# Start-up sequence: input load order, opening masks, and the first group's trip of chosen rows through DRAM into picks

A Trainium2 kernel in raw Bass, reviewed for correctness before it was run.

## The reference

~~~python
import numpy as np
import jax
import jax.numpy as jnp
def _softmax(x, axis=-1):
    return jax.nn.softmax(x, axis=axis)
def _gelu(x):
    return jax.nn.gelu(x, approximate=True)
def _silu(x):
    return jax.nn.silu(x)
def _sigmoid(x):
    return jax.nn.sigmoid(x)
def _layernorm(x, axis=-1, eps=1e-05):
    m = jnp.mean(x, axis=axis, keepdims=True)
    v = jnp.var(x, axis=axis, keepdims=True)
    return (x - m) / jnp.sqrt(v + eps)
def _scatter_add(tgt, idx, src, axis=0):
    return tgt.at[idx].add(src)
def _segment_sum(src, seg, n):
    return jax.ops.segment_sum(src, seg, n)
kernel_name = 'mk_adj_preln_d1_adj_r2_c5be2c'
def setup_inputs(seed: int=0):
    np.random.seed(seed)
    _w = jnp.asarray
    def _rec_inputs():
        import jax
        import jax.numpy as jnp
        _gk = jax.random.key(seed)
        x = -0.0005146 + 1 * jax.random.normal(jax.random.fold_in(_gk, 1), (8, 1024, 128), jnp.float32)
        _w = (1.0 + jnp.arange(1024, dtype=jnp.float32)) ** (-0.5)
        _w = _w / _w.mean()
        _pij = jnp.clip(0.015625 * _w[:, None] * _w[None, :], 0.0, 1.0)
        _a = jax.random.uniform(jax.random.fold_in(_gk, 2), (8, 1024, 1024)) < _pij
        adj = _a.astype(jnp.int32)
        return (x, adj)
    x, adj = _rec_inputs()
    def _L0_gnn_setup():
        import jax, jax.numpy as jnp
        import numpy as np
        B, N, C, OUT, S = (4, 1024, 128, 128, 25)
        DENSITY = 0.008
        key = jax.random.key(seed)
        kA, kX, kW = jax.random.split(key, 3)
        A = jax.random.bernoulli(kA, DENSITY, (B, N, N)).astype(jnp.int32)
        X = jax.random.normal(kX, (B, N, C), dtype=jnp.float32)
        W = jax.random.normal(kW, (2 * C, OUT), dtype=jnp.float32) * np.float32(1.0 / np.sqrt(2 * C))
        b = jnp.zeros((OUT,), dtype=jnp.float32)
        return {'A': A, 'X': X, 'W': W, 'b': b}
    _L0_gnn_all = _L0_gnn_setup()
    _L0_gnn_in = {k: v for k, v in _L0_gnn_all.items() if k in ('W', 'b')}
    del _L0_gnn_all
    return {'x': x, 'adj': adj, 'L0_gnn_W': _L0_gnn_in['W'], 'L0_gnn_b': _L0_gnn_in['b']}
def reference(x, adj, L0_gnn_W, L0_gnn_b):
    import jax
    import jax.numpy as jnp
    def _L0_gnn_ref(A, X, W, b):
        import jax, jax.numpy as jnp
        import numpy as np
        B, N, C, OUT, S = (4, 1024, 128, 128, 25)
        DENSITY = 0.008
        mask = A != 0
        neg_inf = jnp.float32(-jnp.inf)
        pri = -jnp.arange(N, dtype=jnp.float32)
        scores = jnp.where(mask, pri, neg_inf)
        vals, idx = jax.lax.top_k(scores, S)
        valid = vals > neg_inf
        feats = jax.vmap(lambda x, i: x[i])(X, idx)
        feats = jnp.where(valid[..., None], feats, neg_inf)
        agg = feats.max(axis=2)
        degree = mask.sum(axis=-1)
        agg = jnp.where((degree <= S)[..., None], jnp.maximum(agg, 0.0), agg)
        h = jnp.concatenate([X, agg], axis=-1)
        out = jax.nn.relu(jnp.einsum('bnf,fo->bno', h, W) + b)
        return out
    h = jnp.maximum(_layernorm(x, axis=-1), 0.0)
    x = x + _L0_gnn_ref(adj, h, L0_gnn_W, L0_gnn_b)
    return x
_drawn_inputs = setup_inputs
def setup_inputs(seed=0):
    import zlib
    import numpy as np
    out = dict(_drawn_inputs(seed))
    spreads = {'L0_gnn_b': (0.0, 0.1)}
    factors = {}
    for name, (base, spread) in spreads.items():
        noise = np.random.default_rng([zlib.crc32(name.encode()), seed]).standard_normal(out[name].shape)
        drawn = base * np.exp(spread * noise) if base else spread * noise
        out[name] = jnp.asarray(drawn.astype(out[name].dtype))
    for name, factor in factors.items():
        out[name] = (out[name] * factor).astype(out[name].dtype)
    return out
~~~

## The kernel before

This version passed the check below.

~~~python
from contextlib import ExitStack
import concourse.bass as bass
from concourse import mybir
F32 = mybir.dt.float32
F16 = mybir.dt.float16
BF16 = mybir.dt.bfloat16
I32 = mybir.dt.int32
U32 = mybir.dt.uint32
ALU = mybir.AluOpType
ACT = mybir.ActivationFunctionType
AX = mybir.AxisListType
P = 128
NEIGHBOURS = 25
BASE = 4
EPS = 1e-5
SCALE = 4096.0
BIG = 128.0
def build(nc, x, adj, W, b, out):
    B, N, C = x.shape
    K = N // P
    ROWS = 512
    Q = ROWS // P
    GROUPS = B * N // ROWS
    PER_BATCH = N // ROWS
    UNROLL = 2 * PER_BATCH
    ITERS = GROUPS // UNROLL
    PAIRS = K // 2
    HALF = K // 2
    PART = P // 4
    USES = BASE * PAIRS
    READ = USES - 2
    def spread_over(first, last):
        return [[k for k in range(K) if use == first + k * (last - first + 1) // K] for use in range(USES)]
    SELECT_WITH, RANK_WITH = spread_over(6, 13), spread_over(5, 11)
    LATE_EARLY, LATE_REST_USE, COUNT_USE, LATE_HOT_USES = 6, 4, 4, (7, 9)
    MASK_USES, RELU_USE = (5, 8, 10, 12), 13
    STATS_USES, MOMENTS_USE, GAIN_USE = (13, 14), 15, 5
    CHAINS, LINK = 4, 2
    SKEWS = 16 * (2 * CHAINS - 1)
    RING = 2 * K
    FIRST_RING = K + LATE_EARLY
    REST_AT, RANK_AT, LATE_AT = -LATE_EARLY, K - LATE_EARLY, 2 * K - LATE_EARLY
    TURNED = 16 * Q
    assert C == P and K == 8 and PER_BATCH == 2 and BASE == 4
    LANDED = 16 * K
    OUT_OF = 64.0
    adj_v = adj.rearrange("b (h p q) j -> (b h) p (q j)", p=P, q=Q)
    xres_v = x.rearrange("b (h p q) c -> (b h) p (q c)", p=P, q=Q)
    out_v = out.rearrange("b (h p q) c -> (b h) p (q c)", p=P, q=Q)
    x_v = x.rearrange("b (p k) c -> b p (k c)", k=K)
    kept = nc.dram_tensor("kept", [N, ROWS], BF16, kind="Internal").ap()
    kept_by_block = kept.rearrange("(k p) r -> k p r", p=P)
    kept_by_class = kept.rearrange("(p k) r -> p k r", k=K)
    with ExitStack() as ctx:
        def sb(name, shape, dt):
            return ctx.enter_context(nc.sbuf_tensor(name, shape, dt))
        def psum(name, shape, dt):
            return ctx.enter_context(nc.psum_tensor(name, shape, dt))
        def sem(name):
            return ctx.enter_context(nc.semaphore(name))
        ones = sb("ones", [P, P], BF16)
        eye = sb("eye", [P, P], BF16)
        eye32 = sb("eye32", [P, P], F32)
        upto = sb("upto", [P, P], BF16)
        rank_w = sb("rank_w", [P, P], BF16)
        select_w = sb("select_w", [P, P], BF16)
        rest_w = sb("rest_w", [P, P], BF16)
        numbers = sb("numbers", [P, 32], F32)
        numbers_i = sb("numbers_i", [P, 32], I32)
        half_w = sb("half_w", [P, P], BF16)
        half_ones = sb("half_ones", [P, P], BF16)
        late_bias = sb("late_bias", [P, K], F32)
        late_bias_i = sb("late_bias_i", [P, K], I32)
        bias_late = sb("bias_late", [P, 1], F32)
        bias_cut = sb("bias_cut", [P, 1], F32)
        bias_eps = sb("bias_eps", [P, 1], F32)
        bias_in = sb("bias_in", [3, C], F32)
        bias_part = sb("bias_part", [3, 3, C], BF16)
        bias_rest = sb("bias_rest", [3, 2, C], F32)
        bias_sum = sb("bias_sum", [3, 3, C], BF16)
        bias_parts = sb("bias_parts", [3, Q * C], BF16)
        w_in = sb("w_in", [P, 2, C], F32)
        w_scaled = sb("w_scaled", [P, 2, C], F32)
        adj_in = sb("adj_in", [P, 2, Q * N], I32)
        mask = sb("mask", [P, Q, N], BF16)
        mask_t = sb("mask_t", [P, K, ROWS], BF16)
        chosen = sb("chosen", [P, K, ROWS], BF16)
        picks = sb("picks", [P, K, ROWS], BF16)
        rank = sb("rank", [P, 2, K, ROWS], BF16)
        late = sb("late", [P, K, ROWS], BF16)
        late_skew = sb("late_skew", [P, K, ROWS], BF16)
        late_rank = sb("late_rank", [P, K, ROWS], BF16)
        late_most = sb("late_most", [P, 1], F32)
        late_other = sb("late_other", [1, CHAINS], F32)
        late_rounds = sb("late_rounds", [P, 2], I32)
        hot = sb("hot", [P, 3, K, ROWS], F16)
        late_hot = sb("late_hot", [P, K, ROWS], F16)
        x_in = sb("x_in", [P, K, C], F32)
        stats = sb("stats", [P, K, 6], F32)
        moments = sb("moments", [P, K, 2], F32)
        held = sb("held", [P, 4], F32)
        spread = sb("spread", [P, K], F32)
        gain = sb("gain", [P, K], F32)
        h32 = sb("h32", [P, K, C], F32)
        h_hi = sb("h_hi", [P, 2, K, C], F16)
        h_lo = sb("h_lo", [P, 2, K, C], F16)
        hi_skew = sb("hi_skew", [P, 2, K, C], F16)
        lo_skew = sb("lo_skew", [P, 2, K, C], F16)
        h_t = sb("h_t", [P, 2, PER_BATCH, Q, P], F32)
        best = sb("best", [P, 2, 2, 2, ROWS], F32)
        agg_t = sb("agg_t", [P, ROWS], F32)
        xres = sb("xres", [P, 2, Q * C], F32)
        picked = [psum(f"picked{s}", [P, 2, ROWS], F32) for s in range(2)]
        ring = [psum(f"ring{s}", [P, ROWS], F32) for s in range(2)]
        side = psum("side", [P, ROWS], F32)
        final = psum("final", [P, ROWS], F32)
        adj_first = [sem(f"adj_first{q}") for q in range(Q)]
        adj_loaded = [sem(f"adj_loaded{s}") for s in range(2)]
        xres_loaded = [sem(f"xres_loaded{s}") for s in range(2)]
        stored = [sem(f"stored{s}") for s in range(2)]
        x_loaded = sem("x_loaded")
        weights_loaded = sem("weights_loaded")
        bias_step = sem("bias_step")
        basics_made = sem("basics_made")
        consts_made = sem("consts_made")
        mask_made = sem("mask_made")
        mask_turned = sem("mask_turned")
        ring_written = sem("ring_written")
        place_written = sem("place_written")
        chosen_made = sem("chosen_made")
        chosen_stored = sem("chosen_stored")
        picks_loaded = sem("picks_loaded")
        ring_read = sem("ring_read")
        late_made = sem("late_made")
        late_skewed = sem("late_skewed")
        h_skewed = sem("h_skewed")
        count_written = sem("count_written")
        late_reduced = sem("late_reduced")
        rounds_known = sem("rounds_known")
        hot_made = sem("hot_made")
        picked_written = sem("picked_written")
        picked_copied = sem("picked_copied")
        picked_read = sem("picked_read")
        late_hot_made = [sem(f"late_hot_made{s}") for s in range(2)]
        late_written = [sem(f"late_written{s}") for s in range(2)]
        late_read = [sem(f"late_read{s}") for s in range(2)]
        fold_step = sem("fold_step")
        agg_made = sem("agg_made")
        final_written = sem("final_written")
        result_made = sem("result_made")
        stats_made = sem("stats_made")
        moments_made = sem("moments_made")
        spread_made = sem("spread_made")
        gain_made = sem("gain_made")
        centred = sem("centred")
        normed_made = sem("normed_made")
        h_made = sem("h_made")
        lo_made = sem("lo_made")
        h_written = sem("h_written")
        h_turned = sem("h_turned")
        block = ctx.enter_context(nc.Block())
        def over_groups(eng, step):
            with eng.Fori(0, ITERS - 1) as it:
                for u in range(UNROLL):
                    step(it, u)
            for u in range(UNROLL):
                step(ITERS - 1, u)
        def g_of(it, u):
            return it * UNROLL + u
        def batch_of(it, u):
            return it * (UNROLL // PER_BATCH) + u // PER_BATCH
        def at_end(it, u, ahead):
            return isinstance(it, int) and it * UNROLL + u + ahead >= GROUPS
        def ring_of(it, u):
            return (it * UNROLL + u) * RING + FIRST_RING
        @block.sync
        def _(sp):
            def load_adj(g, slot):
                sp.dma_start(adj_in[:, slot, :], adj_v[g]).then_inc(adj_loaded[slot], 16)
            def load_xres(g, slot):
                sp.dma_start(xres[:, slot, :], xres_v[g]).then_inc(xres_loaded[slot], 16)
            def load_x(batch):
                sp.dma_start(x_in[:, :, :].rearrange("p k c -> p (k c)"), x_v[batch]).then_inc(x_loaded, 16)
            def skew(dst, src, signal):
                for r in range(CHAINS):
                    turn = LINK * r
                    sp.dma_start(dst[r::CHAINS, turn:K, :], src[r::CHAINS, 0:K - turn, :]).then_inc(signal, 16)
                    if r:
                        sp.dma_start(dst[r::CHAINS, 0:turn, :], src[r::CHAINS, K - turn:K, :]).then_inc(signal, 16)
            def skew_late(g):
                sp.wait_ge(late_made, PAIRS * (g + 1))
                skew(late_skew, late, late_skewed)
            def skew_h(batch, slot):
                sp.wait_ge(h_made, 2 * batch + 2)
                skew(hi_skew[:, slot], h_hi[:, slot], h_skewed)
                sp.wait_ge(lo_made, batch + 1)
                skew(lo_skew[:, slot], h_lo[:, slot], h_skewed)
            masks_due = sp.alloc_register("sp_masks_due")
            sp.reg_mov(masks_due, 0)
            def turn_masks():
                sp.reg_add(masks_due, masks_due, Q)
                for q in range(Q):
                    sp.wait_ge(mask_made, q + 1)
                    if q == 0:
                        sp.wait_ge(mask_made, masks_due)
                    sp.dma_start_transpose(mask_t[:, :, q * P:(q + 1) * P], mask[:, q, :]).then_inc(mask_turned, 16)
            chosen_due = sp.alloc_register("sp_chosen_due")
            stored_due = sp.alloc_register("sp_stored_due")
            picks_due = sp.alloc_register("sp_picks_due")
            for due in (chosen_due, stored_due, picks_due):
                sp.reg_mov(due, 0)
            def store_chosen(first):
                for k in range(K):
                    sp.reg_add(chosen_due, chosen_due, 1)
                    if k == 0 and not first:
                        sp.wait_ge(picks_loaded, picks_due)
                    sp.wait_ge(chosen_made, chosen_due)
                    sp.dma_start(kept_by_block[k], chosen[:, k, :]).then_inc(chosen_stored, 16)
            def load_picks(ranked):
                sp.reg_add(stored_due, stored_due, LANDED)
                sp.reg_add(picks_due, picks_due, 16)
                if ranked is not None:
                    sp.wait_ge(ring_read, ranked)
                sp.wait_ge(chosen_stored, stored_due)
                sp.dma_start(picks[:, :, :], kept_by_class).then_inc(picks_loaded, 16)
            load_x(0)
            for q in range(Q):
                sp.dma_start(adj_in[:, 0, q * N:(q + 1) * N], adj_v[0][:, q * N:(q + 1) * N]).then_inc(adj_first[q], 16)
            load_adj(1, 1)
            sp.dma_start(w_in[:, :, :], W.rearrange("(s p) n -> p s n", p=P)).then_inc(weights_loaded, 16)
            for i in range(3):
                sp.dma_start(bias_in[i:i + 1, :], b.rearrange("(a n) -> a n", a=1)).then_inc(weights_loaded, 16)
            load_xres(0, 0)
            load_xres(1, 1)
            sp.reg_add(masks_due, masks_due, Q)
            for q in range(Q):
                sp.wait_ge(mask_made, q + 1)
                sp.dma_start_transpose(mask_t[:, :, q * P:(q + 1) * P], mask[:, q, :]).then_inc(mask_turned, 16)
            load_adj(2, 0)
            store_chosen(True)
            load_picks(None)
            turn_masks()
            load_adj(3, 1)
            skew_h(0, 0)
            skew_late(0)
            store_chosen(False)
            load_picks(K)
            turn_masks()
            def step(it, u):
                g = g_of(it, u)
                if not at_end(it, u, 4):
                    load_adj(g + 4, u % 2)
                if u % PER_BATCH == 0 and not at_end(it, u, PER_BATCH):
                    sp.wait_ge(normed_made, batch_of(it, u) + 1)
                    load_x(batch_of(it, u) + 1)
                if not at_end(it, u, 2):
                    store_chosen(False)
                    load_picks(ring_of(it, u) + RANK_AT + K)
                if not at_end(it, u, 1):
                    skew_late(g + 1)
                    if u % PER_BATCH == PER_BATCH - 1:
                        skew_h(batch_of(it, u + 1), ((u + 1) // PER_BATCH) % 2)
                if not at_end(it, u, 3):
                    turn_masks()
                sp.wait_ge(result_made, g + 2)
                sp.dma_start(out_v[g], xres[:, u % 2, :]).then_inc(stored[u % 2], 16)
                sp.wait_ge(stored[u % 2], 16 * (it * (UNROLL // 2) + u // 2 + 1))
                if not at_end(it, u, 2):
                    load_xres(g + 2, u % 2)
            over_groups(sp, step)
        @block.gpsimd
        def _(pool):
            nc.gpsimd.memset(ones[:, :], 1.0).then_inc(basics_made, 1)
            nc.gpsimd.memset(eye32[:, :], 1.0).then_inc(basics_made, 1)
            nc.gpsimd.iota(numbers_i[:, :], pattern=[[1, 32]], base=0, channel_multiplier=0).then_inc(basics_made, 1)
            nc.gpsimd.iota(late_bias_i[:, :], pattern=[[0, CHAINS], [P, LINK]], base=1, channel_multiplier=1).then_inc(basics_made, 1)
            nc.gpsimd.memset(half_ones[:, :], 0.5).then_inc(basics_made, 1)
            nc.gpsimd.memset(bias_cut[:, :], NEIGHBOURS + 0.5 - OUT_OF).then_inc(basics_made, 1)
            nc.gpsimd.memset(bias_eps[:, :], EPS).then_inc(basics_made, 1)
            nc.gpsimd.memset(bias_late[:, :], -(BASE + 0.5)).then_inc(basics_made, 1)
            pool.wait_ge(basics_made, 8)
            line = dict(pattern=[[1, P]], channel_multiplier=-1, fill=0.0)
            nc.gpsimd.affine_select(out=eye[:, :], in_=ones[:, :], compare_op=ALU.is_equal, base=0, **line).then_inc(basics_made, 1)
            nc.gpsimd.affine_select(out=upto[:, :], in_=ones[:, :], compare_op=ALU.is_ge, base=0, **line).then_inc(basics_made, 1)
            nc.gpsimd.affine_select(out=eye32[:, :], in_=eye32[:, :], compare_op=ALU.is_equal, base=0, **line).then_inc(basics_made, 1)
            def low_part(batch, slot):
                pool.wait_ge(h_made, 2 * batch + 2)
                nc.gpsimd.tensor_tensor(h_lo[:, slot, :, :], h32[:, :, :], h_hi[:, slot, :, :], ALU.subtract).then_inc(lo_made, 1)
            def normalize(batch):
                pool.wait_ge(gain_made, 2 * batch + 2)
                if isinstance(batch, int) and batch == 0:
                    pool.wait_ge(mask_made, Q)
                mean = moments[:, :, 0:1].to_broadcast([P, K, C])
                nc.gpsimd.tensor_tensor(h32[:, :, :], x_in[:, :, :], mean, ALU.subtract).then_inc(centred, 1)
                pool.wait_ge(centred, batch + 1)
                scale = gain[:, :].unsqueeze(2).to_broadcast([P, K, C])
                nc.gpsimd.tensor_tensor(h32[:, :, :], h32[:, :, :], scale, ALU.mult).then_inc(normed_made, 1)
            normalize(0)
            def step(it, u):
                g = g_of(it, u)
                if not at_end(it, u, 1):
                    if u % PER_BATCH == PER_BATCH - 1:
                        normalize(batch_of(it, u + 1))
                        low_part(batch_of(it, u + 1), ((u + 1) // PER_BATCH) % 2)
            over_groups(pool, step)
        @block.scalar
        def _(act):
            act.wait_ge(basics_made, 8)
            def await_masks(slot):
                act.reg_add(turned_due, turned_due, TURNED)
                act.reg_add(adj_due[slot], adj_due[slot], 16)
                act.wait_ge(mask_turned, TURNED)
                act.wait_ge(mask_turned, turned_due)
                act.wait_ge(adj_loaded[slot], adj_due[slot])
            def make_masks(slot, quarters):
                if 0 in quarters:
                    await_masks(slot)
                for q in quarters:
                    counts = adj_in[:, slot, q * N:(q + 1) * N].bitcast(U32)
                    nc.scalar.activation(mask[:, q, :], counts, ACT.Sign).then_inc(mask_made, 1)
            def stage(at, k, dst, bias):
                act.wait_ge(ring_written, at + k + 1)
                nc.scalar.activation(dst[:, k, :], ring[k % 2][:, :], ACT.Relu, bias=bias).then_inc(ring_read, 1)
            def choose(g, k):
                if k == 0 and not (isinstance(g, int) and g == 0):
                    act.wait_ge(chosen_stored, LANDED * g)
                act.wait_ge(place_written, g * K + k + 1)
                nc.scalar.activation(chosen[:, k, :], side[:, :], ACT.Sign, bias=bias_cut[:, 0:1], scale=-1.0).then_inc(chosen_made, 1)
            def find_late(p, s, ranked):
                act.wait_ge(ring_read, ranked)
                nc.scalar.activation(late[:, 2 * p:2 * p + 2, :], rank[:, s, 2 * p:2 * p + 2, :], ACT.Sign,
                                     bias=bias_late[:, 0:1]).then_inc(late_made, 1)
            def spreads(batch):
                act.wait_ge(moments_made, K * batch + K)
                nc.scalar.activation(spread[:, :], moments[:, :, 1], ACT.Sqrt, bias=bias_eps[:, 0:1]).then_inc(spread_made, 1)
            def relu_parts(batch, slot):
                act.wait_ge(normed_made, batch + 1)
                nc.scalar.activation(h_hi[:, slot, :, :], h32[:, :, :], ACT.Relu).then_inc(h_made, 1)
                act.wait_ge(h_made, 2 * batch + 1)
                nc.scalar.activation(h32[:, :, :], h32[:, :, :], ACT.Relu).then_inc(h_made, 1)
            def turned_h(batch, slot):
                dst = h_t[:, slot, :, :, :].rearrange("c h q (a n) -> c n q h a", n=2)
                for n, bank in enumerate((side, final)):
                    act.wait_ge(h_written, 2 * batch + n + 1)
                    nc.scalar.copy(dst[:, n, :, :, :],
                                   bank[:, :].rearrange("c (q h a) -> c q h a", q=Q, h=PER_BATCH)).then_inc(h_turned, 1)
            def first_maxima(g, s, half):
                act.wait_ge(picked_written, g * USES + s + 1)
                nc.scalar.copy(best[:, half, s, :, :], picked[s][:, :, :]).then_inc(picked_copied, 1)
            turned_due = act.alloc_register("act_turned_due")
            adj_due = [act.alloc_register(f"act_adj_due{s}") for s in range(2)]
            for due in (turned_due, *adj_due):
                act.reg_mov(due, 0)
            spreads(0)
            for k in range(K):
                choose(0, k)
            make_masks(1, range(Q))
            turned_h(0, 0)
            act.wait_ge(consts_made, 3)
            for k in range(K):
                stage(0, k, rank[:, 0], late_bias[:, 0:1])
            find_late(0, 0, K)
            for s in range(2):
                first_maxima(0, s, 0)
            for p in range(1, PAIRS):
                find_late(p, 0, K)
            for k in range(K):
                choose(1, k)
            for k in range(LATE_EARLY):
                stage(K, k, late_rank, late_bias[:, k:k + 1])
            make_masks(0, range(Q))
            def step(it, u):
                g = g_of(it, u)
                at = ring_of(it, u)
                more = not at_end(it, u, 1)
                new_batch = more and u % PER_BATCH == PER_BATCH - 1
                batch, slot = batch_of(it, u + 1), ((u + 1) // PER_BATCH) % 2
                for use in range(PAIRS, USES):
                    if use == LATE_REST_USE:
                        for k in range(LATE_EARLY, K):
                            stage(at + REST_AT, k, late_rank, late_bias[:, k:k + 1])
                    for k in RANK_WITH[use] if more else []:
                        stage(at + RANK_AT, k, rank[:, (u + 1) % 2], late_bias[:, 0:1])
                    for k in SELECT_WITH[use] if not at_end(it, u, 2) else []:
                        choose(g + 2, k)
                    if use in MASK_USES and not at_end(it, u, 3):
                        make_masks((u + 1) % 2, [MASK_USES.index(use)])
                    if use == RELU_USE and new_batch:
                        relu_parts(batch, slot)
                if more:
                    for p in range(PAIRS):
                        find_late(p, (u + 1) % 2, at + RANK_AT + 2 * p + 2)
                if new_batch:
                    turned_h(batch, slot)
                if u % PER_BATCH == 0 and not at_end(it, u, PER_BATCH):
                    spreads(batch_of(it, u) + 1)
                if more:
                    for s in range(2):
                        first_maxima(g + 1, s, (u + 1) % 2)
                    act.wait_ge(fold_step, g + 1)
                    for k in range(LATE_EARLY):
                        stage(at + LATE_AT, k, late_rank, late_bias[:, k:k + 1])
            over_groups(act, step)
        @block.tensor
        def _(pe):
            def take(at):
                if not isinstance(at, int) or at >= 2:
                    pe.wait_ge(ring_read, at - 1)
            def accumulate(at, k, terms):
                take(at + k)
                for i, (w, m) in enumerate(terms):
                    last = nc.tensor.matmul(ring[k % 2][:, :], w[:, :], m, start=(i == 0), stop=(i == len(terms) - 1))
                last.then_inc(ring_written, 1)
            def place(g, k, counted):
                if k == 0:
                    pe.wait_ge(mask_turned, TURNED * (g + 1))
                    if counted is not None:
                        pe.wait_ge(late_reduced, counted)
                else:
                    pe.wait_ge(chosen_made, g * K + k)
                    nc.tensor.matmul(side[:, :], rest_w[:, :], mask_t[:, k - 1, :], start=False, stop=True, skip_group_check=True)
                nc.tensor.matmul(side[:, :], select_w[:, :], mask_t[:, k, :], start=(k == 0), stop=True,
                                 skip_group_check=True).then_inc(place_written, 1)
            def ranks(g, at, k):
                if k == 0:
                    pe.wait_ge(picks_loaded, 16 * (g + 1))
                accumulate(at, k, [(half_w, picks[:, k, :])])
            def late_ranks(g, at, k):
                if k == 0:
                    pe.wait_ge(late_skewed, SKEWS * (g + 1))
                terms = [(half_w, late_skew[:, k, :])]
                if k % LINK:
                    terms.append((half_ones, late_skew[:, k - 1, :]))
                accumulate(at, k, terms)
            def count(g):
                for i in range(LINK):
                    for c in range(CHAINS):
                        last = nc.tensor.matmul(side[c * PART:(c + 1) * PART, :], half_ones[:, 0:PART], late_skew[:, LINK * c + i, :],
                                                start=(i == 0), stop=(i == LINK - 1))
                last.then_inc(count_written, 1)
            def turn_h(batch, first):
                pe.wait_ge(h_made, 2 * batch + 2)
                for n, bank in enumerate((side, final)):
                    if n == 0:
                        pe.wait_ge(chosen_made, K if first else K * (2 * batch + 1))
                    elif not first:
                        pe.wait_ge(result_made, 2 * batch)
                    for j in range(4):
                        last = nc.tensor.transpose(bank[:, j * P:(j + 1) * P], h32[:, 4 * n + j, :], eye32[:, :])
                    last.then_inc(h_written, 1)
            def pick(dst, hi, lo, k, onehot, slot, start, stop):
                nc.tensor.matmul(dst, hi[:, slot, k, :], onehot, start=start, stop=False)
                return nc.tensor.matmul(dst, lo[:, slot, k, :], onehot, start=False, stop=stop)
            def pick_pair(g, use, slot):
                t, p = use // PAIRS, use % PAIRS
                if p == 0:
                    pe.wait_ge(hot_made, g * BASE + t + 1)
                if use in (2, 3):
                    pe.wait_ge(picked_copied, g * 2 + use - 1)
                if use > 3:
                    pe.wait_ge(picked_read, g * READ + use - 3)
                for j in range(2):
                    last = pick(picked[p % 2][:, j, :], h_hi, h_lo, 2 * p + j, hot[:, t % 3, 2 * p + j, :], slot, True, True)
                last.then_inc(picked_written, 1)
            def project(g, it, u, new_batch):
                slot = (u // PER_BATCH) % 2
                pe.wait_ge(result_made, g + 1)
                if u % PER_BATCH == 0:
                    pe.wait_ge(h_turned, 2 * batch_of(it, u) + 2)
                if new_batch:
                    pe.wait_ge(h_turned, 2 * batch_of(it, u + 1) + 2)
                part = u % PER_BATCH
                nc.tensor.matmul(final[:, :], ones[0:3, :], bias_parts[:, :], start=True, stop=False)
                for q in range(Q):
                    nc.tensor.matmul(final[:, q * C:(q + 1) * C], h_t[:, slot, part, q, :], w_scaled[:, 0, :],
                                     start=False, stop=False)
                pe.wait_ge(agg_made, g + 1)
                for q in range(Q):
                    last = nc.tensor.matmul(final[:, q * C:(q + 1) * C], agg_t[:, q * P:(q + 1) * P], w_scaled[:, 1, :],
                                            start=False, stop=(q == Q - 1))
                last.then_inc(final_written, 1)
            rounds_done = pe.alloc_register("pe_rounds_done")
            pe.reg_mov(rounds_done, 0)
            known_due = pe.alloc_register("pe_known_due")
            pe.reg_mov(known_due, 0)
            pe.wait_ge(basics_made, 11)
            pe.wait_ge(consts_made, 6)
            for k in range(K):
                place(0, k, None)
            turn_h(0, True)
            for k in range(K):
                ranks(0, 0, k)
            pe.wait_ge(lo_made, 1)
            for use in range(PAIRS):
                pick_pair(0, use, 0)
            pe.wait_ge(h_turned, 2)
            for k in range(K):
                place(1, k, None)
            for k in range(LATE_EARLY):
                late_ranks(0, K, k)
            pe.wait_ge(chosen_made, 2 * K)
            count(0)
            pe.wait_ge(consts_made, 11)
            def step(it, u):
                g = g_of(it, u)
                at = ring_of(it, u)
                more = not at_end(it, u, 1)
                slot = (u // PER_BATCH) % 2
                next_slot = ((u + 1) // PER_BATCH) % 2
                new_batch = more and u % PER_BATCH == PER_BATCH - 1
                done = pe.snap(rounds_done)
                for use in range(PAIRS, USES):
                    if use == USES - 1 and u % PER_BATCH == 0:
                        pe.wait_ge(h_skewed, 2 * SKEWS * (batch_of(it, u) + 1))
                    pick_pair(g, use, slot)
                    if use == LATE_REST_USE:
                        for k in range(LATE_EARLY, K):
                            late_ranks(g, at + REST_AT, k)
                    for k in RANK_WITH[use] if more else []:
                        ranks(g + 1, at + RANK_AT, k)
                    for k in SELECT_WITH[use] if not at_end(it, u, 2) else []:
                        place(g + 2, k, (CHAINS + 1) * g + 1)
                if new_batch:
                    turn_h(batch_of(it, u + 1), False)
                pe.reg_add(known_due, known_due, 1)
                pe.wait_ge(rounds_known, 1)
                pe.wait_ge(rounds_known, known_due)
                n = pe.value_load(late_rounds[0:1, u % 2:u % 2 + 1], min_val=1, max_val=NEIGHBOURS)
                with pe.Fori(0, n) as r:
                    for s in range(2):
                        pe.wait_ge(picked_read, (g + 1) * READ - 1 + s)
                        pe.wait_ge(late_hot_made[s], done + (r + (g + 1)))
                        pe.wait_ge(late_read[s], done + r + 1)
                        for j in range(2):
                            for i in range(LINK):
                                k = s * HALF + j * LINK + i
                                last = pick(picked[s][:, j, :], hi_skew, lo_skew, k, late_hot[:, k, :], slot, i == 0, i == LINK - 1)
                        last.then_inc(late_written[s], 1)
                pe.reg_add(rounds_done, rounds_done, n)
                if more:
                    done = pe.snap(rounds_done)
                    if new_batch:
                        pe.wait_ge(lo_made, batch_of(it, u + 1) + 1)
                    for use in (0, 1):
                        pe.wait_ge(late_read[use], done + 1)
                        pick_pair(g + 1, use, next_slot)
                if more:
                    late_ranks(g + 1, at + LATE_AT, 0)
                    late_ranks(g + 1, at + LATE_AT, 1)
                    pick_pair(g + 1, 2, next_slot)
                    late_ranks(g + 1, at + LATE_AT, 2)
                    pick_pair(g + 1, 3, next_slot)
                    late_ranks(g + 1, at + LATE_AT, 3)
                project(g, it, u, new_batch)
                if more:
                    for k in range(4, LATE_EARLY):
                        late_ranks(g + 1, at + LATE_AT, k)
                    if not at_end(it, u, 2):
                        pe.wait_ge(chosen_made, K * (g + 3))
                    count(g + 1)
            over_groups(pe, step)
        @block.vector
        def _(dve):
            def first_mask(q):
                dve.wait_ge(adj_first[q], 16)
                nc.vector.tensor_scalar(mask[:, q, :], adj_in[:, 0, q * N:(q + 1) * N], 0.0, None, ALU.not_equal).then_inc(mask_made, 1)
            def first_parts():
                dve.wait_ge(normed_made, 1)
                nc.vector.tensor_scalar(h_hi[:, 0, :, :], h32[:, :, :], 0.0, None, ALU.max).then_inc(h_made, 1)
                dve.wait_ge(h_made, 1)
                nc.vector.tensor_scalar(h32[:, :, :], h32[:, :, :], 0.0, None, ALU.max).then_inc(h_made, 1)
                dve.wait_ge(h_made, 2)
                nc.vector.tensor_tensor(h_lo[:, 0, :, :], h32[:, :, :], h_hi[:, 0, :, :], ALU.subtract).then_inc(lo_made, 1)
            def stats_of(batch, classes):
                dve.wait_ge(x_loaded, 16 * batch + 16)
                for k in classes:
                    nc.vector.bn_stats(stats[:, k, :], x_in[:, k, :]).then_inc(stats_made, 1)
            def moments_of(batch):
                dve.wait_ge(stats_made, K * (batch + 1))
                nc.vector.memset(held[:, 3:4], 0.0)
                for k in range(K):
                    nc.vector.bn_aggr(moments[:, k, :], stats[:, k, :]).then_inc(moments_made, 1)
            def make_gain(batch):
                dve.wait_ge(spread_made, batch + 1)
                nc.vector.reciprocal(gain[:, :], spread[:, :]).then_inc(gain_made, 1)
                dve.wait_ge(gain_made, 2 * batch + 1)
                nc.vector.tensor_scalar(gain[:, :], gain[:, :], SCALE, None, ALU.mult).then_inc(gain_made, 1)
            def make_hot(t, s):
                nc.vector.tensor_scalar(hot[:, (t - 1) % 3, :, :], rank[:, s, :, :], float(t), None,
                                        ALU.is_equal).then_inc(hot_made, 1)
            def count_rounds(g, s):
                dve.wait_ge(count_written, g + 1)
                nc.vector.tensor_reduce(late_most[:, :], side[:, :], AX.X, ALU.max).then_inc(late_reduced, 1)
                dve.wait_ge(late_reduced, (CHAINS + 1) * g + 1)
                for c in range(CHAINS):
                    nc.vector.tensor_scalar(late_other[:, c:c + 1], late_most[c * PART:c * PART + 1, :], LINK * P / 2, 1.0, ALU.add,
                                            ALU.max).then_inc(late_reduced, 1)
                dve.wait_ge(late_reduced, (CHAINS + 1) * (g + 1))
                nc.vector.tensor_reduce(late_rounds[0:1, s:s + 1], late_other[:, :], AX.X, ALU.max).then_inc(rounds_known, 1)
            def take_pair(g, use, half):
                s = use % 2
                if use < PAIRS:
                    dve.wait_ge(picked_copied, 2 * g + s + 1)
                dve.wait_ge(picked_written, g * USES + use + 1)
                nc.vector.tensor_tensor(best[:, half, s, :, :], picked[s][:, :, :], best[:, half, s, :, :],
                                        ALU.max).then_inc(picked_read, 1)
            def make_late_hot(i, which):
                part = slice(i * HALF, (i + 1) * HALF)
                nc.vector.tensor_scalar(late_hot[:, part, :], late_rank[:, part, :], which, None,
                                        ALU.is_equal).then_inc(late_hot_made[i], 1)
            def finish_group(g, s, loaded):
                dve.wait_ge(final_written, g + 1)
                dve.wait_ge(xres_loaded[s], loaded)
                nc.vector.scalar_tensor_tensor(out=xres[:, s, :], in0=final[:, :], scalar=0.0, in1=xres[:, s, :],
                                               op0=ALU.max, op1=ALU.add).then_inc(result_made, 1)
            rounds_done = dve.alloc_register("dve_rounds_done")
            dve.reg_mov(rounds_done, 0)
            for i, opened in enumerate((result_made, late_read[0], late_read[1])):
                nc.vector.memset(held[:, i:i + 1], 0.0).then_inc(opened, 1)
            stats_of(0, range(K))
            moments_of(0)
            first_mask(0)
            make_gain(0)
            for q in range(1, Q):
                first_mask(q)
            dve.wait_ge(basics_made, 11)
            nc.vector.tensor_copy(numbers[:, :], numbers_i[:, :]).then_inc(consts_made, 1)
            nc.vector.scalar_tensor_tensor(out=rank_w[:, :], in0=eye[:, :], scalar=BIG, in1=upto[:, :], op0=ALU.mult,
                                           op1=ALU.add).then_inc(consts_made, 1)
            nc.vector.tensor_scalar(late_bias[:, :], late_bias_i[:, :], 0.5, -BIG / 2, ALU.mult, ALU.add).then_inc(consts_made, 1)
            dve.wait_ge(consts_made, 2)
            nc.vector.tensor_scalar(half_w[:, :], rank_w[:, :], 0.5, None, ALU.mult).then_inc(consts_made, 1)
            nc.vector.scalar_tensor_tensor(out=select_w[:, :], in0=eye[:, :], scalar=-OUT_OF, in1=upto[:, :], op0=ALU.mult,
                                           op1=ALU.add).then_inc(consts_made, 1)
            dve.wait_ge(consts_made, 5)
            nc.vector.tensor_tensor(rest_w[:, :], ones[:, :], select_w[:, :], ALU.subtract).then_inc(consts_made, 1)
            dve.wait_ge(weights_loaded, 64)
            nc.vector.tensor_scalar(w_scaled[:, :, :], w_in[:, :, :], 1.0 / SCALE, None, ALU.mult).then_inc(consts_made, 1)
            rest = bias_in
            for i in range(3):
                nc.vector.tensor_copy(bias_part[:, i, :], rest[:, :]).then_inc(bias_step, 1)
                dve.wait_ge(bias_step, 2 * i + 1)
                if i < 2:
                    nc.vector.tensor_tensor(bias_rest[:, i, :], rest[:, :], bias_part[:, i, :], ALU.subtract).then_inc(bias_step, 1)
                    rest = bias_rest[:, i, :]
                    dve.wait_ge(bias_step, 2 * i + 2)
            nc.vector.tensor_scalar(bias_sum[:, 0, :], bias_part[:, 0, :], eye32[0:3, 0:1], None, ALU.mult).then_inc(bias_step, 1)
            for i in (1, 2):
                dve.wait_ge(bias_step, 5 + i)
                nc.vector.scalar_tensor_tensor(out=bias_sum[:, i, :], in0=bias_part[:, i, :], scalar=eye32[0:3, i:i + 1],
                                               in1=bias_sum[:, i - 1, :], op0=ALU.mult, op1=ALU.add).then_inc(bias_step, 1)
            dve.wait_ge(bias_step, 8)
            for q in range(Q):
                nc.vector.tensor_copy(bias_parts[:, q * C:(q + 1) * C], bias_sum[:, 2, :]).then_inc(consts_made, 1)
            first_parts()
            dve.wait_ge(ring_read, K)
            make_hot(1, 0)
            make_hot(2, 0)
            take_pair(0, 2, 0)
            make_hot(3, 0)
            take_pair(0, 3, 0)
            def step(it, u):
                g, s = g_of(it, u), u % 2
                at = ring_of(it, u)
                more = not at_end(it, u, 1)
                new_batch = more and u % PER_BATCH == PER_BATCH - 1
                batch = batch_of(it, u + 1)
                ahead = u % PER_BATCH == 0 and not at_end(it, u, PER_BATCH)
                for use in range(PAIRS, USES):
                    t, p = use // PAIRS, use % PAIRS
                    take_pair(g, use, s)
                    if use == 5:
                        make_hot(BASE, s)
                    if use == COUNT_USE:
                        count_rounds(g, s)
                    if use in LATE_HOT_USES:
                        dve.wait_ge(ring_read, at + REST_AT + K)
                        make_late_hot(LATE_HOT_USES.index(use), numbers[:, 1:2])
                    if use in STATS_USES and ahead:
                        half = STATS_USES.index(use)
                        stats_of(batch_of(it, u) + 1, range(half * HALF, (half + 1) * HALF))
                    if use == MOMENTS_USE and ahead:
                        moments_of(batch_of(it, u) + 1)
                    if use == GAIN_USE and new_batch:
                        make_gain(batch)
                if more:
                    dve.wait_ge(ring_read, at + RANK_AT + K)
                    make_hot(1, 1 - s)
                done = dve.snap(rounds_done)
                dve.wait_ge(rounds_known, 1)
                dve.wait_ge(rounds_known, g + 1)
                n = dve.value_load(late_rounds[0:1, s:s + 1], min_val=1, max_val=NEIGHBOURS)
                with dve.Fori(0, n) as r:
                    for i in range(2):
                        dve.wait_ge(late_written[i], done + r + 1)
                        nc.vector.tensor_tensor(best[:, s, i, :, :], picked[i][:, :, :], best[:, s, i, :, :],
                                                ALU.max).then_inc(late_read[i], 1)
                        make_late_hot(i, numbers[:, bass.ds(r + 2, 1)])
                dve.reg_add(rounds_done, rounds_done, n)
                done = dve.snap(rounds_done)
                for i in range(2):
                    dve.wait_ge(late_read[i], done + 1)
                nc.vector.tensor_tensor(best[:, s, 0, :, :], best[:, s, 0, :, :], best[:, s, 1, :, :], ALU.max).then_inc(fold_step, 1)
                dve.wait_ge(fold_step, g + 1)
                nc.vector.tensor_tensor(agg_t[:, :], best[:, s, 0, 0, :], best[:, s, 0, 1, :], ALU.max).then_inc(agg_made, 1)
                if more:
                    make_hot(2, 1 - s)
                    take_pair(g + 1, 2, 1 - s)
                    make_hot(3, 1 - s)
                if more:
                    take_pair(g + 1, 3, 1 - s)
                finish_group(g, s, 16 * (it * (UNROLL // 2) + u // 2 + 1))
            over_groups(dve, step)
_INS = ["x", "adj", "L0_gnn_W", "L0_gnn_b"]
def kernel(**inputs):
    import numpy as _np
    import concourse.bacc as _bacc
    from concourse import mybir as _mybir
    from concourse.bass_utils import run_bass_kernel_spmd as _run
    nc = _bacc.Bacc("TRN2", target_bir_lowering=False, num_devices=1)
    arrays, args = {}, []
    for name in _INS:
        a = _np.ascontiguousarray(inputs[name])
        arrays[f"in_{name}_dram"] = a
        args.append(nc.dram_tensor(f"in_{name}_dram", a.shape, _mybir.dt.from_np(a.dtype), kind="ExternalInput").ap())
    shape = inputs["x"].shape
    args.append(nc.dram_tensor("out_0_dram", shape, _mybir.dt.float32, kind="ExternalOutput").ap())
    build(nc, *args)
    r = _run(nc, [arrays], core_ids=[0])
    return r.results[0]["out_0_dram"]
~~~

## The change

The change shortens the time before the first group's rank matmuls can start. The quarters of the first adjacency block are loaded and turned into masks before x and its statistics, and the second adjacency block is loaded after the first transposes. For group 0 the reload of `picks` is cut into eight pieces of 16 partitions: the 128 rows of `kept` written from block k are exactly what partitions 16k to 16k+15 need, so each piece is fetched one step behind its store. Later groups keep the whole-tile `load_picks`, with `picks_loaded` counted from group 1.

~~~diff
--- before.py
+++ after.py
@@ -129,8 +129,9 @@
         place_written = sem("place_written")
         chosen_made = sem("chosen_made")
         chosen_stored = sem("chosen_stored")
         picks_loaded = sem("picks_loaded")
+        first_loaded = sem("first_loaded")
         ring_read = sem("ring_read")
         late_made = sem("late_made")
         late_skewed = sem("late_skewed")
         h_skewed = sem("h_skewed")
@@ -215,19 +216,22 @@
                     if k == 0 and not first:
                         sp.wait_ge(picks_loaded, picks_due)
                     sp.wait_ge(chosen_made, chosen_due)
                     sp.dma_start(kept_by_block[k], chosen[:, k, :]).then_inc(chosen_stored, 16)
+            def first_picks(k):
+                sp.wait_ge(chosen_stored, 16 * (k + 1))
+                part = P // K
+                sp.dma_start(picks[k * part:(k + 1) * part, :, :], kept_by_class[k * part:(k + 1) * part]).then_inc(first_loaded, 16)
             def load_picks(ranked):
                 sp.reg_add(stored_due, stored_due, LANDED)
                 sp.reg_add(picks_due, picks_due, 16)
                 if ranked is not None:
                     sp.wait_ge(ring_read, ranked)
                 sp.wait_ge(chosen_stored, stored_due)
                 sp.dma_start(picks[:, :, :], kept_by_class).then_inc(picks_loaded, 16)
-            load_x(0)
             for q in range(Q):
                 sp.dma_start(adj_in[:, 0, q * N:(q + 1) * N], adj_v[0][:, q * N:(q + 1) * N]).then_inc(adj_first[q], 16)
-            load_adj(1, 1)
+            load_x(0)
             sp.dma_start(w_in[:, :, :], W.rearrange("(s p) n -> p s n", p=P)).then_inc(weights_loaded, 16)
             for i in range(3):
                 sp.dma_start(bias_in[i:i + 1, :], b.rearrange("(a n) -> a n", a=1)).then_inc(weights_loaded, 16)
             load_xres(0, 0)
@@ -235,16 +239,24 @@
             sp.reg_add(masks_due, masks_due, Q)
             for q in range(Q):
                 sp.wait_ge(mask_made, q + 1)
                 sp.dma_start_transpose(mask_t[:, :, q * P:(q + 1) * P], mask[:, q, :]).then_inc(mask_turned, 16)
+            load_adj(1, 1)
             load_adj(2, 0)
-            store_chosen(True)
-            load_picks(None)
+            sp.reg_add(chosen_due, chosen_due, K)
+            sp.reg_add(stored_due, stored_due, LANDED)
+            for k in range(K):
+                sp.wait_ge(chosen_made, k + 1)
+                sp.dma_start(kept_by_block[k], chosen[:, k, :]).then_inc(chosen_stored, 16)
+                if k:
+                    first_picks(k - 1)
+            first_picks(K - 1)
             turn_masks()
             load_adj(3, 1)
             skew_h(0, 0)
             skew_late(0)
-            store_chosen(False)
+            sp.wait_ge(first_loaded, LANDED)
+            store_chosen(True)
             load_picks(K)
             turn_masks()
             def step(it, u):
                 g = g_of(it, u)
@@ -421,10 +433,12 @@
                     nc.tensor.matmul(side[:, :], rest_w[:, :], mask_t[:, k - 1, :], start=False, stop=True, skip_group_check=True)
                 nc.tensor.matmul(side[:, :], select_w[:, :], mask_t[:, k, :], start=(k == 0), stop=True,
                                  skip_group_check=True).then_inc(place_written, 1)
             def ranks(g, at, k):
-                if k == 0:
-                    pe.wait_ge(picks_loaded, 16 * (g + 1))
+                if isinstance(g, int) and g == 0:
+                    pe.wait_ge(first_loaded, LANDED)
+                elif k == 0:
+                    pe.wait_ge(picks_loaded, 16 * g)
                 accumulate(at, k, [(half_w, picks[:, k, :])])
             def late_ranks(g, at, k):
                 if k == 0:
                     pe.wait_ge(late_skewed, SKEWS * (g + 1))
@@ -616,14 +630,13 @@
             rounds_done = dve.alloc_register("dve_rounds_done")
             dve.reg_mov(rounds_done, 0)
             for i, opened in enumerate((result_made, late_read[0], late_read[1])):
                 nc.vector.memset(held[:, i:i + 1], 0.0).then_inc(opened, 1)
+            for q in range(Q):
+                first_mask(q)
             stats_of(0, range(K))
             moments_of(0)
-            first_mask(0)
             make_gain(0)
-            for q in range(1, Q):
-                first_mask(q)
             dve.wait_ge(basics_made, 11)
             nc.vector.tensor_copy(numbers[:, :], numbers_i[:, :]).then_inc(consts_made, 1)
             nc.vector.scalar_tensor_tensor(out=rank_w[:, :], in0=eye[:, :], scalar=BIG, in1=upto[:, :], op0=ALU.mult,
                                            op1=ALU.add).then_inc(consts_made, 1)
~~~

## The check

The check is the build for the chip, then a run in the instruction-level simulator with its race detector on. The run must end, and the outputs must be finite and agree with the reference within bounds. The ways it can end:

A. it passes
B. a data race: two accesses to the same memory (SBUF, PSUM or DRAM) that nothing orders, a PSUM bank conflict among them
C. a semaphore race: a wait that different increments can meet, or an increment or clear that is not ordered with a wait and can change what the wait sees
D. deadlock or hang: instructions wait on each other for ever, whether the build finds the cycle, the simulator stops, or the run times out
E. NaN or inf turns up in an output or on the way
F. wrong values: finite, but they differ from the reference by more than the check allows
G. a read of memory that was never written or still holds another tile's data, or an access out of bounds
H. the build refuses the kernel: no space, an operand or instruction that the hardware rules do not allow, or a check of the builder such as low-precision accumulation
I. the chip stops the program with an error

## The review, before the run

**Mapping.** Block k of `kept_by_block` is rows 128k..128k+127. Partition p of `kept_by_class` holds rows 8p..8p+7, so partitions 16k..16k+15 hold those same 128 rows. Shapes agree: `[16, 8, 512]` on both sides. `ranks` reads every partition of `picks`, and it waits for all eight pieces: `pe.wait_ge(first_loaded, LANDED)`, LANDED = 128. Safe.

**Store to piecewise reload through `kept`.** The only order is `sp.wait_ge(chosen_stored, 16 * (k + 1))`. The issue order on the sync queue is:
- store 0
- store 1, then wait for 16, load piece 0
- store 2, then wait for 32, load piece 1
- and so on, up to store 7 and piece 6; then wait for 128, load piece 7

When the wait for 16 runs, stores 0 and 1 are both issued, and nothing made store 1 wait for store 0. `chosen_made` says only that ScalarE has written the source. Both stores add 16 to `chosen_stored`, so up to 32 increments are pending against a threshold of 16.

Store 1 alone can meet that wait, or some engines of each can. The same holds for thresholds 32 to 112, each with one extra store outstanding. Only the last wait, 128 of 128, is unambiguous.

The Trainium skill's page "DMA: Bandwidth & Descriptors" says that completion is not FIFO per issuing engine. It also says that two DMAs in flight on one semaphore can pass an intermediate wait before the earlier one has landed. Sharing the SP queue therefore does not close this. If the wait passes early, piece k reads rows of `kept` that are unwritten or still being written.

The earlier version never waited on a partial sum of DMAs in flight. `load_picks` waited for all 128, `mask_turned` for all 64, and `weights_loaded` for all 64. The opening quarters had one semaphore each, `adj_first[q]`.

**Counts after start-up.** `chosen_due` is set to 8 and `stored_due` to 128. Group 1's stores use 9..16 and its load waits for 256. `picks_due` is 16 after group 1, matching `16 * g` in `ranks` for g = 1. Group 2 uses 32 on both sides. In the loop g + 1 is never 0, so the new branch is taken only at start-up. Safe.

**Reuse of `kept`, `chosen` and `picks`.** `sp.wait_ge(first_loaded, LANDED)` precedes group 1's stores, so `kept` is not overwritten early. `choose(1, 0)` waits for `chosen_stored` at 128, so `chosen` is free. `load_picks(K)` waits for `ring_read` at 8, so the group 0 matmuls are done with `picks`. Safe.

**Moved loads.** `load_adj(1, 1)` now follows the four transposes; ScalarE waits for it through `adj_loaded[1]`. `load_adj(2, 0)` still follows `mask_made` at 4, so the reads of slot 0 are finished. Safe.

**VectorE order.** `first_mask` depends only on `adj_first`. `stats_of` still waits for `x_loaded`, `moments_of` for `stats_made`, and `make_gain` for `spread_made`. ScalarE's `spreads(0)` needs only the moments, so there is no cycle.

**Deadlock.** The sync queue waits for `chosen_made` 1..8, which needs `mask_turned` at 64 and `consts_made` at 6. VectorE reaches both without `picks`. `turn_masks` needs adjacency block 1, which is already issued. No cycle.

**PSUM, numerics, build.** The PSUM bank order is unchanged and no arithmetic changed. DMA slices at multiples of 16 partitions are ordinary.

**Least trusted place:** the wait in `first_picks`, reached for k = 0..6 with the next store already in flight on the same semaphore. The detector should object to the wait itself. It could instead name the DRAM access, or accept the code if it treats one queue as ordered.

A 0.12, B 0.11, C 0.72, D 0.01, E 0.005, F 0.01, G 0.015, H 0.005, I 0.005

Forecast: C.

## The result

The version failed with a semaphore race.

~~~text
SemaphoreRace: SP (I-85) waits for semaphore $120 chosen_stored >= 16, which can be met by SP (I-81) (incremented it to 16) and also by SP (I-83) (incremented it to 32): on hardware the wait may pass after either.
~~~

## The repair

A later version passed the same check. Against the failing version:

~~~diff
--- before.py
+++ after.py
@@ -130,6 +130,7 @@
         chosen_made = sem("chosen_made")
         chosen_stored = sem("chosen_stored")
         picks_loaded = sem("picks_loaded")
+        first_stored = [sem(f"first_stored{i}") for i in range(2)]
         first_loaded = sem("first_loaded")
         ring_read = sem("ring_read")
         late_made = sem("late_made")
@@ -217,10 +218,10 @@
                         sp.wait_ge(picks_loaded, picks_due)
                     sp.wait_ge(chosen_made, chosen_due)
                     sp.dma_start(kept_by_block[k], chosen[:, k, :]).then_inc(chosen_stored, 16)
-            def first_picks(k):
-                sp.wait_ge(chosen_stored, 16 * (k + 1))
-                part = P // K
-                sp.dma_start(picks[k * part:(k + 1) * part, :, :], kept_by_class[k * part:(k + 1) * part]).then_inc(first_loaded, 16)
+            def first_picks(i):
+                part = slice(i * (P // 2), (i + 1) * (P // 2))
+                sp.wait_ge(first_stored[i], 16 * HALF)
+                sp.dma_start(picks[part, :, :], kept_by_class[part]).then_inc(first_loaded, 16)
             def load_picks(ranked):
                 sp.reg_add(stored_due, stored_due, LANDED)
                 sp.reg_add(picks_due, picks_due, 16)
@@ -243,18 +244,17 @@
             load_adj(1, 1)
             load_adj(2, 0)
             sp.reg_add(chosen_due, chosen_due, K)
-            sp.reg_add(stored_due, stored_due, LANDED)
             for k in range(K):
                 sp.wait_ge(chosen_made, k + 1)
-                sp.dma_start(kept_by_block[k], chosen[:, k, :]).then_inc(chosen_stored, 16)
-                if k:
-                    first_picks(k - 1)
-            first_picks(K - 1)
+                sp.dma_start(kept_by_block[k], chosen[:, k, :]).then_inc(first_stored[k // HALF], 16)
+                if k == K - 2:
+                    first_picks(0)
+            first_picks(1)
             turn_masks()
             load_adj(3, 1)
             skew_h(0, 0)
             skew_late(0)
-            sp.wait_ge(first_loaded, LANDED)
+            sp.wait_ge(first_loaded, 32)
             store_chosen(True)
             load_picks(K)
             turn_masks()
@@ -334,8 +334,11 @@
                 act.wait_ge(ring_written, at + k + 1)
                 nc.scalar.activation(dst[:, k, :], ring[k % 2][:, :], ACT.Relu, bias=bias).then_inc(ring_read, 1)
             def choose(g, k):
-                if k == 0 and not (isinstance(g, int) and g == 0):
-                    act.wait_ge(chosen_stored, LANDED * g)
+                if k == 0 and isinstance(g, int) and g == 1:
+                    for i in range(2):
+                        act.wait_ge(first_stored[i], 16 * HALF)
+                elif k == 0 and not (isinstance(g, int) and g == 0):
+                    act.wait_ge(chosen_stored, LANDED * (g - 1))
                 act.wait_ge(place_written, g * K + k + 1)
                 nc.scalar.activation(chosen[:, k, :], side[:, :], ACT.Sign, bias=bias_cut[:, 0:1], scale=-1.0).then_inc(chosen_made, 1)
             def find_late(p, s, ranked):
@@ -435,7 +438,7 @@
                                  skip_group_check=True).then_inc(place_written, 1)
             def ranks(g, at, k):
                 if isinstance(g, int) and g == 0:
-                    pe.wait_ge(first_loaded, LANDED)
+                    pe.wait_ge(first_loaded, 32)
                 elif k == 0:
                     pe.wait_ge(picks_loaded, 16 * g)
                 accumulate(at, k, [(half_w, picks[:, k, :])])
~~~

## Which parts matter

Each of these was run through the same check:

- the repair without its part at lines 220 to 223 (from `def first_picks(k):`) of the failing version: deadlocked ("DeadlockException: Deadlock detected! / simulate(): machine quiescent with 24 timeline(s) still parked — deadlock: /   core 0 I-1645: parked on DeviceAcquire { device: Engine { engine: PE, component: WAIT_STAGE }, role: OTHER, parts: DeviceParts { mask: 65535, mode: 0 } }")
- the repair without its part at lines 246 to 252 (from `sp.reg_add(stored_due, stored_due, LANDED)`) of the failing version: was refused by the build ("IndexError: list index out of range /   line 745, in kernel: build(nc, *args) /   line 178, in build: @block.sync")
- the repair without its part at lines 257 to 257 (from `sp.wait_ge(first_loaded, LANDED)`) of the failing version: deadlocked ("DeadlockException: Deadlock detected! / simulate(): machine quiescent with 8 timeline(s) still parked — deadlock: /   core 0 I-135: parked on SemWait { wait: SyncWait { sync_type: semaphore, id: 124, ant_name: Some("first_loaded"), wait_mode: sem_ge_imm, wait_value: Some(128), wait_reg: None }, receive_overhead_ns: 0 }")
- the repair without its part at lines 337 to 338 (from `if k == 0 and not (isinstance(g, int) and g == 0):`) of the failing version: deadlocked ("DeadlockException: Deadlock detected! / simulate(): machine quiescent with 35 timeline(s) still parked — deadlock: /   core 0 I-137: parked on SemWait { wait: SyncWait { sync_type: semaphore, id: 119, ant_name: Some("chosen_made"), wait_mode: sem_ge_reg, wait_value: None, wait_reg: Some("SP_sp_chosen_due") }, receive_overhead_ns: 0 }")
- the repair without its part at lines 438 to 438 (from `pe.wait_ge(first_loaded, LANDED)`) of the failing version: deadlocked ("DeadlockException: Deadlock detected! / simulate(): machine quiescent with 24 timeline(s) still parked — deadlock: /   core 0 I-127: parked on SemWait { wait: SyncWait { sync_type: semaphore, id: 126, ant_name: Some("late_made"), wait_mode: sem_ge_imm, wait_value: Some(4), wait_reg: None }, receive_overhead_ns: 0 }")
- only the part of the repair at lines 133 to 133 (from `first_loaded = sem("first_loaded")`) of the failing version: failed with a semaphore race, as before

## Why

The fault is the wait in `first_picks`, `sp.wait_ge(chosen_stored, 16 * (k + 1))`, together with the loop that calls it one step late:

`if k:` / `first_picks(k - 1)`

On the sync queue the order is:
- Store k=0 is issued and adds 16 to `chosen_stored` on completion.
- Store k=1 is issued and also adds 16. Nothing before it waits for store 0 to land. `chosen_made` only says that ScalarE has written the source.
- `first_picks(0)` waits for `chosen_stored >= 16`.

At that wait two DMAs can be outstanding, worth 32, against a threshold of 16. The message reports this: the wait "can be met by SP (I-81) (incremented it to 16) and also by SP (I-83) (incremented it to 32)". The two totals identify the stores of k=0 and k=1. The value 16 therefore does not say that block 0 of `kept` has landed, yet the next DMA reads block 0. By the code, the waits at 32 to 112 can each have one extra store in flight in the same way. The tool stopped at the first, so no run shows them separately. The last wait, 128 of 128, is sound.

**What removes it.** Two parts of the repair work together.
- Lines 246 to 252 send the stores to `first_stored[k // HALF]`, four stores to each of two semaphores.
- Lines 220 to 223 wait for `16 * HALF` = 64, which is everything that semaphore ever receives.

`first_picks(0)` comes after store 6, but stores 4 to 6 count on the other semaphore and cannot help meet its wait. The halves match the layout: partitions 0 to 63 of `picks` need rows 0 to 511 of `kept`, which are blocks 0 to 3. This cures the ordering and does not merely quiet the checker, since each wait now means that all the rows it guards are written. The price is two pieces instead of eight.

**What follows from it.** The other parts keep the counts consistent.
- `chosen_stored` now starts with group 1. Hence `choose` waits on `first_stored` for group 1 and on `LANDED * (g - 1)` later, and the early `reg_add` on `stored_due` goes.
- `first_loaded` now ends at 2 × 16 = 32, so both of its waits change from 128.

The part runs agree.
- With the old `first_picks`, the sync queue reaches a wait on `chosen_stored` before `store_chosen(True)`, the first code that still increments it. It waits on its own later work. The tool printed a parked PE instruction; the SP wait is read from the code.
- With the old loop, index 2 of a two-element list is used, so the build refuses.
- With either old `first_loaded` wait, 128 is never reached.
- With the old `choose`, ScalarE waits for group 1's stores before making group 1's `chosen`, while the sync queue waits on `chosen_made` before issuing those stores.
- With only the new semaphore declared, the race remains.

The reordered loads, the reordered `first_mask` and the `16 * g` count on `picks_loaded` all stay in the passing version, so they are not what failed.

**Not settled.** Keeping eight pieces with one semaphore per store should satisfy the same rule, but it was not run. Nor was removing the `stored_due` line alone, or placing `first_picks(0)` elsewhere.

## On a chip

Yes, it could do harm: the wait could pass before block 0 had fully landed, and the piece load could then bring unwritten or stale rows of `kept` into `picks`, giving wrong ranks for group 0. This rests on the Trainium skill's page "DMA: Bandwidth & Descriptors", which says that completion is not FIFO per issuing engine and reports stale data on trn2 when two DMAs in flight shared one semaphore. This kernel was not run on a chip.

## The review in hindsight

The review was right in letter and place. The step that decided it was listing the sync queue's issue order and comparing what was outstanding with the threshold: "up to 32 increments are pending against a threshold of 16". It also closed the tempting excuse that all these DMAs sit on one queue, and noted that `chosen_made` orders only the source. The tool's message names the same first wait and the same two stores by their running totals.

Its extension to thresholds 32 to 112 follows from the code, though the run stopped at the first. Its checks of the reordered loads and of the `picks_loaded` counts are consistent with the repaired version, which keeps both and passes. The repair changed the eight-piece split and the `chosen_stored` counts, so its checks of those rest on the code alone. No real flaw stands out.

## What to carry to other kernels

When a whole transfer is split into pieces so that consumption can start early, write down at each wait which DMAs may have been issued on that semaphore by the time the wait is met. If their increments add up to more than the threshold, and nothing made the later DMAs wait for the earlier ones to land, the wait does not say which of them landed, even when one queue issued them all. The repair here gave the stores behind each piece their own semaphore and waited for that semaphore's full count. Moving increments to another semaphore shifts every later count on the old one: here, leaving the wait in `choose` unchanged led to a deadlock, and so did leaving either `first_loaded` wait at the count for eight pieces.
